# A change to a kernel

A Trainium2 kernel in raw Bass for eight cores. Each change is traced through the code before it is run; then its result is given, and at the end why.

## The inputs

From the reference program:

~~~python
kernel_name = 'mk_conv_attn_hybrid_d4_conv_nchw256_r2_7b7df3'
~~~

The reference program's inputs, by name, type and shape, before any split over the cores:

~~~text
x: float32 [4, 128, 32, 32]
L0_conv_w_qkv: float32 [384, 128]
L0_conv_b_qkv: float32 [384]
L1_conv_theta_w: float32 [64, 128]
L1_conv_theta_b: float32 [64]
L1_conv_phi_w: float32 [64, 128]
L1_conv_phi_b: float32 [64]
L1_conv_g_w: float32 [64, 128]
L1_conv_g_b: float32 [64]
L1_conv_W_w: float32 [128, 64]
L1_conv_W_b: float32 [128]
L1_conv_bn_gamma: float32 [128]
L1_conv_bn_beta: float32 [128]
L2_attn_w_qkv: float32 [128, 3072]
L2_attn_w_proj: float32 [1024, 128]
L2_attn_b_proj: float32 [128]
L2_ffn_router_w: float32 [8, 128]
L2_ffn_w1: float32 [8, 128, 128]
L2_ffn_b1: float32 [8, 128]
L2_ffn_w2: float32 [8, 128, 128]
L2_ffn_b2: float32 [8, 128]
L3_attn_W_in: float32 [584, 128]
L3_attn_conv_w: float32 [320, 4]
L3_attn_conv_b: float32 [320]
L3_attn_dt_bias: float32 [8]
L3_attn_A_log: float32 [8]
L3_attn_Dp: float32 [8]
L3_attn_gnorm_w: float32 [256]
L3_attn_norm_w: float32 [128]
L3_attn_W_out: float32 [128, 256]
L3_ffn_Wg: float32 [128, 8]
L3_ffn_bg: float32 [8]
L3_ffn_W1: float32 [8, 128, 512]
L3_ffn_b1: float32 [8, 512]
L3_ffn_W2: float32 [8, 512, 128]
L3_ffn_b2: float32 [8, 128]
~~~

## The kernel

This version passes the check below. Parts that the changes do not touch are left out, as marked.

~~~python
from contextlib import ExitStack
import concourse.bass as bass
from concourse import mybir
ALU = mybir.AluOpType
ACT = mybir.ActivationFunctionType
AX = mybir.AxisListType
F32 = mybir.dt.float32
BF16 = mybir.dt.bfloat16
F32R = mybir.dt.float32r
ds = bass.ds
CORES = 8
P = 128
B, C, HH, WW = 4, 128, 32, 32
N = HH * WW
# ... lines 15 to 28 left out
CI = 64
# ... lines 30 to 32 left out
HALF = N // 2
CL = N // P
OWN0 = CL // 2
BOTH = [slice(0, HALF), slice(HALF, N)]
OWN = [slice(HALF, N)]
E = 8
TOPK = 2
PARTS = 3
DI, DS, NH = 256, 32, 8
HD = DI // NH
CD = DI + 2 * DS
TAPS = 4
RMS_EPS = 1.1920929e-07
def wait(eng, sem, value):
    if value > 0:
        eng.wait_ge(sem, value)
class Chain:
    def __init__(self, eng, sem):
        self.eng, self.sem, self.base, self.n = eng, sem, 0, 0
    def at(self, base):
# ... lines 53 to 57 left out
def build(nc, A, out):
    ctx = ExitStack()
    with ctx:
        def sem(name):
            return ctx.enter_context(nc.semaphore(name))
        def sb(name, shape, dt=F32, where=ctx):
            return where.enter_context(nc.sbuf_tensor(name, shape, dt))
        def sb_top(name, shape, dt=F32, where=ctx):
            return where.enter_context(nc.sbuf_tensor(name, shape, dt, side="right"))
        ps = ctx.enter_context(nc.psum_tensor("ps", [P, 8, 512], F32))
        side = sb("side", [P, 2])
        ident = sb("ident", [P, P])
        identb = sb("identb", [P, P], BF16)
        eps5 = sb("eps5", [P, 1])
# ... lines 72 to 74 left out
        ones = sb("ones", [P, P])
# ... lines 76 to 84 left out
        sz = sb("sz", [P, 2, HALF], where=in_two_parts)
# ... lines 86 to 88 left out
        XN = sb("XN", [P, N])
# ... lines 90 to 94 left out
        XO = sb("XO", [P, N])
# ... lines 96 to 171 left out
        PROB_AT = [sum((i + 5) * P for i in range(s)) for s in range(5)]
        prob2 = sb_top("prob2", [P, PROB_AT[4]], where=sD)
        def prob_keys(s, first, n):
            at = PROB_AT[s % 4] + first * P
# ... lines 176 to 249 left out
        dpar = sb_top("dpar", [P, NH])
        gnw = sb_top("gnw", [P, 2])
        nw = sb_top("nw", [P, 1])
        upto = sb_top("upto", [P, P])
        after = sb_top("after", [P, P])
# ... lines 255 to 260 left out
        wzh = sb_top("wzh", [P, DI], F32R)
        wzl = sb_top("wzl", [P, DI], F32R)
        woutg = sb_top("woutg", [P, 2, P])
        moe2 = Moe("moe2", 4, OWN, [moe1])
        sE = ExitStack()
        xrh = sb("xrh", [P, 2, TAPS - 1 + HALF], F32R, where=sE)
        xrl = sb("xrl", [P, 2, TAPS - 1 + HALF], F32R, where=sE)
        small = {n: sb("ss_" + n, [P, CL, NH], where=sE) for n in
                 ("dtr", "mag", "u", "den", "s", "s2", "poly", "pos", "dt", "a", "wst")}
        ea = sb("ea", [P, NH], where=sE)
        sums = sb("sums", [P, 2, OWN0 + CL // 2, NH], where=sE)
# ... lines 272 to 288 stand in the diff
        gy, gsq, osb = dev, sq, XN[:, 0:HALF]
        sE.close()
        d_x = [sem("d_x0"), sem("d_x1")]
        d_const = sem("d_const")
        d_weights = [sem(f"d_weights{group}") for group in range(6)]
        d_out = sem("d_out")
        stage_end = sem("stage_end")
        dve_chain = sem("dve_chain")
        casts_ready, fill_done = sem("casts_ready"), sem("fill_done")
        block = ctx.enter_context(nc.Block())
        gst_ready, gst_mm, gstd_ready, xpad_ready, pj0_mm, pj0_out = (sem(n) for n in (
            "gst_ready", "gst_mm", "gstd_ready", "xpad_ready", "pj0_mm", "pj0_out"))
        qm_ready, s0_ready, sub_done, exp_done, rsum0_ready, norm0_done, upd_ready = (sem(n) for n in (
            "qm_ready", "s0_ready", "sub_done", "exp_done", "rsum0_ready", "norm0_done", "upd_ready"))
        pt_mm, pt_out, v0_mm, v0_out, pv0_done, od_out, x0_done = (sem(n) for n in (
            "pt_mm", "pt_out", "v0_mm", "v0_out", "pv0_done", "od_out", "x0_done"))
        th_mm, th_out, pg_mm, pg_out, pg_ready, gT_mm, gT_out = (sem(n) for n in (
            "th_mm", "th_out", "pg_mm", "pg_out", "pg_ready", "gT_mm", "gT_out"))
        f_mm, f_max, f_exp, rsum1_ready, p1_norm, t1_mm = (sem(n) for n in (
            "f_mm", "f_max", "f_exp", "rsum1_ready", "p1_norm", "t1_mm"))
        d_phi = [sem(f"d_phi{b}") for b in range(B)]
        p1_out = [sem("p1_out0"), sem("p1_out1")]
        wy_mm, wy_out, bstd_ready, bn_ready, bn_out = (sem(n) for n in (
            "wy_mm", "wy_out", "bstd_ready", "bn_ready", "bn_out"))
        mean_mm, sq_done, var_mm, std_done, xn_done, xh_done = (sem(n) for n in (
            "mean_mm", "sq_done", "var_mm", "std_done", "xn_done", "xh_done"))
        centre_ready = sem("centre_ready")
        rstd_ready, rb_mm, rms_std, rms_ready, rms_mm = (sem(n) for n in (
            "rstd_ready", "rb_mm", "rms_std", "rms_ready", "rms_mm"))
        w3_mm, pc_mm, pc_out, pc_low = (sem(n) for n in ("w3_mm", "pc_mm", "pc_out", "pc_low"))
        sc_mm, mx_done, ex_done, rc_done, nm_done = (sem(n) for n in ("sc_mm", "mx_done", "ex_done", "rc_done", "nm_done"))
        t_mm = [sem("t_mm0"), sem("t_mm1")]
        t_out = [sem("t_out0"), sem("t_out1")]
        t_low = [sem("t_low0"), sem("t_low1")]
        pv_mm, xo_done = sem("pv_mm"), sem("xo_done")
        w3h_ready, w3l_ready = sem("w3h_ready"), sem("w3l_ready")
        lg_mm, lsub_ready, ex_ready, wp_ready, wT_mm, wT_out = (sem(n) for n in (
            "lg_mm", "lsub_ready", "ex_ready", "wp_ready", "wT_mm", "wT_out"))
        xl_done, hw_out, hh_out, pool_chain = (sem(n) for n in ("xl_done", "hw_out", "hh_out", "pool_chain"))
        up_mm, g_out, h_out, cb_mm, cb_out, dn_mm, yw_out, xa_done, xa_start, wh_out, wl_out, b2_ready = (sem(n) for n in (
            "up_mm", "g_out", "h_out", "cb_mm", "cb_out", "dn_mm", "yw_out", "xa_done", "xa_start", "wh_out",
            "wl_out", "b2_ready"))
        xr_ready, xrh_done, xrl_done, lead_ready, wk_ready, wkh_ready, wkl_ready, cb_ready, d_cb = (sem(n) for n in (
# ... lines 332 to 343 stand in the diff
            eng.drain().then_inc(stage_end, 1)
            if meanwhile:
                meanwhile()
            eng.wait_ge(stage_end, ENGINES * (k + 1))
        W_CONST = [(ident, "ident"), (side, "side")]
        W_STAGE1 = [(w0, "w0"), (b0, "b0"), (group4, "group4"), (hmask, "hmask"),
                    (parity, "parity")]
        W_STAGE2 = [(thw, "thw"), (pgw, "pgw"), (ww[CI:2 * CI, :], "ww"), (thb, "thb"), (pgb, "pgb"), (wb, "wb"), (bng, "bng"), (self_, "sel"), (tie, "tie")]
# ... lines 352 to 369 left out
        def turns(s):
            t = tile_of(s)[2]
            return [(s % 2, 0, t + 1)] if t < 4 else [(0, 0, 4), (1, 4, t - 3)]
# ... lines 373 to 384 left out
        MADE = FIRST_MADE + [piece for s in range(TILES) for piece in made_at(s)]
# ... lines 386 to 404 left out
        def _(sp):
# ... lines 406 to 408 left out
            sp.dma_start(X[:, 0:N], A["x"][0]).then_inc(d_x[0], 16)
# ... lines 410 to 413 left out
            for b in range(1, B):
                sp.dma_start(X[:, b * N:(b + 1) * N], A["x"][b]).then_inc(d_x[1], 16)
# ... lines 416 to 436 left out
        def _(pe):
            def stage1():
# ... lines 439 to 447 left out
                def project(b, n):
                    bank = 6 + n % 2
                    kind, piece = PIECE_ORDER[n][0], int(PIECE_ORDER[n][1])
                    wait(pe, w3l_ready, 2 * (b - 1))
                    wait(pe, xpad_ready, 2 * b + (1 if kind == "q" else 2))
                    wait(pe, pj0_out, PIECES * b + n - 1)
                    if kind == "k":
                        mm = pe.matmul(ps[:, bank, 0:SIDE * WIN], w0[:, P:2 * P],
                                       xband[:, b % 2, 2 * piece, :, :].rearrange("p x y -> p (x y)"), start=True, stop=True)
                        if piece == KPIECES - 1:
                            mm = pe.matmul(ps[:, bank, SIDE * WIN:SIDE * (WIN + BS)].rearrange("p (x y) -> p x y", y=BS),
                                           w0[:, P:2 * P], xband[:, b % 2, NB - 1, :, BS:WIN], start=True, stop=True)
                    else:
                        for m in range(4):
                            mm = pe.matmul(ps[:, bank, m * P:(m + 1) * P].rearrange("p (x y) -> p x y", y=BS), w0[:, 0:P],
                                           xband[:, b % 2, 4 * piece + m, 2:2 + WW, 2:2 + BS], start=True, stop=True)
                    mm.then_inc(pj0_mm, 1)
# ... lines 465 to 534 left out
            def idle(n, bank):
                for m in range(n):
                    pe.matmul(ps[:, bank, :].rearrange("p (m q) -> p m q", q=P), identb[:], identb[:].unsqueeze(1).broadcast_to([P, 4, P]),
                              start=True, stop=True)
            def stage2(k):
# ... lines 540 to 546 left out
                def project(s):
                    wait(pe, pg_out, s - 3)
                    pe.matmul(ps[:, 2 + s % 4, :], pgw[:], X[:, s * TT:(s + 1) * TT], start=True, stop=True).then_inc(pg_mm, 1)
# ... lines 550 to 556 left out
                def scores(u):
# ... lines 558 to 561 left out
                    for i in range(2):
                        for hf, keys in enumerate((pg, phi_low)):
                            rows = slice(hf * CI, (hf + 1) * CI)
# ... lines 565 to 604 left out
            def norm(c, k, src, cols, rms=False, moe=None):
# ... lines 606 to 621 left out
                def spread(dst, inverses, i):
                    for m in range(tiles):
                        mm = pe.matmul(ps[:, dst, m * P:(m + 1) * P], inverses[:, i, m:m + 1].broadcast_to([P, P]), ident[:],
                                       start=True, stop=True)
                    return mm
# ... lines 627 to 636 left out
                if moe:
                    for i, x in enumerate(cols):
                        pe.wait_ge(xn_done, NORM_OUT[c] + i + 1)
                        for m in range(tiles):
                            at = i * tiles + m
# ... lines 642 to 647 left out
            def stage3(k):
                pe.wait_ge(w3l_ready, 4)
                pe.wait_ge(casts_ready, 3)
                def make(n):
                    kind, what, bank = MADE[n]
# ... lines 653 to 655 left out
                    if kind == "q":
                        hf, g = divmod(what, H2)
                        part, x, at = g // 4, BOTH[hf], slice(g % 4 * P, (g % 4 + 1) * P)
# ... lines 659 to 728 left out
            def experts1(m, k):
# ... lines 730 to 738 left out
                def spread(u):
                    t, e = divmod(u, E)
                    wait(pe, hw_out, u - 1)
                    if u < 2:
                        pe.wait_ge(wT_out, u + 1)
                    pe.matmul(ps[:, 6 + u % 2, :], sel[:, e, :], m.wT[:, t * TT:(t + 1) * TT], start=True, stop=True).then_inc(cb_mm, 1)
# ... lines 745 to 774 left out
            def experts2(m, k):
# ... lines 776 to 785 left out
                def spread(e):
                    wait(pe, cb_out, e - 1)
                    pe.matmul(ps[:, 6 + e % 2, :], sel[:, e, :], m.wT[:], start=True, stop=True).then_inc(cb_mm, 1)
# ... lines 789 to 813 left out
            def stage5(k):
# ... lines 815 to 820 left out
                def conv(i):
                    c, m = divmod(i, OWN0)
                    width = DI + DS if c == 0 else CD
                    if i == 0:
                        pe.wait_ge(xrl_done, 1)
                        pe.wait_ge(lead_ready, 1)
                        pe.wait_ge(wkl_ready, 1)
                        pe.wait_ge(d_cb, 16 * PARTS)
                    if i == OWN0:
                        pe.wait_ge(xrh_done, 3)
                        pe.wait_ge(xrl_done, 3)
                    wait(pe, silu_ready, i - 1)
                    dst = ps[:, 1 + i % 2, 0:width]
                    pe.matmul(dst, ones3[:], cbr[:, 0:width], start=True, stop=False)
                    for tap in range(TAPS):
                        x = slice(m * P + tap, (m + 1) * P + tap)
                        mm = in_parts(pe, dst, xrh[:, c, x], xrl[:, c, x], wkh[:, tap, 0:width], wkl[:, tap, 0:width],
                                      start=False, stop=(tap == TAPS - 1))
                    mm.then_inc(cv_mm, 1)
                def decays():
                    pe.wait_ge(a_ready, 1)
                    a = small["a"]
                    pe.matmul(ps[:, 0, 0:OWN0 * NH], upto[:], a[:, OWN0:CL, :].rearrange("p c h -> p (c h)"), start=True, stop=True)
                    pe.matmul(ps[:, 0, OWN0 * NH:2 * OWN0 * NH], ones[:], a[:, OWN0:CL, :].rearrange("p c h -> p (c h)"),
                              start=True, stop=True)
                    to_end = ps[:, 0, CL * NH:2 * CL * NH]
                    pe.matmul(to_end, after[:], a[:].rearrange("p c h -> p (c h)"), start=True, stop=False)
                    for n in range(1, OWN0):
                        mm = pe.matmul(to_end[:, 0:(OWN0 - n) * NH], ones[:], a[:, n:OWN0, :].rearrange("p c h -> p (c h)"),
                                       start=False, stop=(n == OWN0 - 1))
# ... lines 851 to 870 stand in the diff
                                h = 4 * r + q
# ... lines 872 to 974 stand in the diff
            norm(0, 2, XO, BOTH)
            stage3(3)
            norm(1, None, XO, BOTH, moe=moe1)
            experts1(moe1, 4)
            norm(2, None, XO, BOTH, rms=True)
            stage5(5)
            norm(3, None, XO, OWN, moe=moe2)
            experts2(moe2, 6)
        @block.vector
        def _(dve):
            link = Chain(dve, dve_chain)
            def stage1():
# ... lines 987 to 995 left out
                def group_vars(k, images):
# ... lines 997 to 1000 left out
                    dve.tensor_tensor(gvar[:, images], gdev[:, images], gmv[:, images, 1], ALU.add).then_inc(gst_ready, 1)
# ... lines 1002 to 1027 left out
                def invert(n):
# ... lines 1029 to 1031 left out
                    dve.reciprocal(sum0[:, n % 2, :], sum0[:, n % 2, :]).then_inc(rsum0_ready, 1)
# ... lines 1033 to 1060 left out
            def stage2(k):
# ... lines 1062 to 1108 left out
                for i in range(NB):
                    dve.wait_ge(bn_out, i * P // TT + 1)
                    x = slice(i * P, (i + 1) * P)
                    hf, part, at = i // 4, i // 2 % 2, slice(i % 2 * P, (i % 2 + 1) * P)
# ... lines 1113 to 1157 left out
            def stage3(k):
                wait_loaded(dve, 2)
                def low_piece(n):
                    kind, what, bank = MADE[n]
# ... lines 1162 to 1212 left out
            def router(m, group):
# ... lines 1214 to 1233 left out
                inverse = m.top[:].unsqueeze(2).broadcast_to([P, cl, E])
# ... lines 1235 to 1269 left out
            def experts2(m, k):
# ... lines 1271 to 1275 left out
                def weigh(e):
# ... lines 1277 to 1279 left out
                    dve.scalar_tensor_tensor(m.yw[:, e % 2, :], ps[:, 4 + e % 2, :], m.b2[:, e:e + 1], m.cb[:, e % 2, :],
                                             ALU.add, ALU.mult).then_inc(yw_out, 1)
# ... lines 1282 to 1290 left out
                dve.tensor_tensor(x, x, m.yw[:, (E - 1) % 2, :], ALU.add).then_inc(xa_done, 1)
                end_stage(dve, k)
            def conv_weights():
                wait_loaded(dve, MAMBA)
                dve.tensor_tensor(wk[:], cwb[:], wx[:].unsqueeze(1).broadcast_to([P, TAPS, CD]), ALU.mult).then_inc(wk_ready, 1)
# ... lines 1296 to 1300 left out
            def low_weights2(first, last):
                m = moe2
                for n in range(first, last):
                    e, j = divmod(n, 2)
                    l, w, h = ((m.w1l, m.w1, m.w1h), (m.w2l, m.w2, m.w2h))[j]
                    dve.wait_ge(wh_out, m.w0 + n + 1)
                    low(dve, l[:, e, :], w[:, e, :], h[:, e, :]).then_inc(wl_out, 1)
            def stage5(k):
# ... lines 1309 to 1315 left out
                link(dve.tensor_scalar(v["den"], v["u"], 2.0, None, ALU.add))
                link(dve.reciprocal(v["den"], v["den"]))
                link(dve.tensor_tensor(v["s"], v["u"], v["den"], ALU.mult))
                link(dve.tensor_tensor(v["s2"], v["s"], v["s"], ALU.mult))
                terms = 9
                link(dve.tensor_scalar(v["poly"], v["s2"], 1.0 / (2 * terms + 1), None, ALU.mult))
                for n in range(terms - 1, 0, -1):
                    link(dve.scalar_tensor_tensor(v["poly"], v["poly"], 1.0 / (2 * n + 1), v["s2"], ALU.add, ALU.mult))
                link(dve.scalar_tensor_tensor(v["poly"], v["poly"], 1.0, v["s"], ALU.add, ALU.mult))
# ... lines 1325 to 1390 stand in the diff
            norm(0, 2, XO, BOTH, XN)
            stage3(3)
            norm(1, None, XO, BOTH, XN, moe=moe1)
            experts1(moe1, 4)
            norm(2, None, XO, BOTH, xr, rms=True)
            stage5(5)
            norm(3, None, XO, OWN, XN, moe=moe2)
            experts2(moe2, 6)
        @block.scalar
        def _(act):
            def stage1():
# ... lines 1402 to 1408 left out
                def copy_piece(b, n):
                    bank = 6 + n % 2
# ... lines 1411 to 1425 left out
                def copy_probT(n):
                    wait(act, pt_mm, n + 1)
                    wait(act, pv0_done, n - 1)
                    act.activation(probT[:, n % 2, :, :].rearrange("p m q -> p (m q)"), ps[:, 2, :], ACT.Copy).then_inc(pt_out, 1)
                def exps(n):
                    wait(act, sub_done, n + 1)
                    pr = prob[:, n % 4, :, :].rearrange("p j k -> p (j k)")
                    act.activation(pr, pr, ACT.Exp).then_inc(exp_done, 1)
                def copy_values(n):
                    wait(act, v0_mm, n + 1)
                    wait(act, pv0_done, n - 1)
                    act.activation(vw[:, n % 2, :, :].rearrange("p m c -> p (m c)"), ps[:, 3, :], ACT.Copy).then_inc(v0_out, 1)
# ... lines 1438 to 1448 left out
                act.activation(identb[:], ident[:], ACT.Copy).then_inc(casts_ready, 1)
                act.activation(wmask[:], wmaskf[:], ACT.Copy).then_inc(casts_ready, 1)
                for m in range(4):
                    copy_piece(0, m)
                for n in range(GROUPS + LAG0 + 1):
# ... lines 1454 to 1465 left out
                    if n in FOLD_AT:
                        for j in range(2):
                            k = 2 * FOLD_AT.index(n) + j
                            act.wait_ge(w3_mm, k + 1)
                            act.activation(w3h[:, k, :], ps[:, 6 + j, :], ACT.Copy).then_inc(w3h_ready, 1)
# ... lines 1471 to 1474 left out
            def early_sqrt():
                act.activation(warm[:, 0:1], eps5[:], ACT.Sqrt)
            def stage2(k):
# ... lines 1478 to 1485 left out
                def exps(s):
                    act.wait_ge(f_max, s + 1)
                    wait(act, t1_mm, 2 * (s - 1))
                    wait(act, p1_norm, s - 1)
                    for t in range(4):
                        act.activation(prob1[:, s % 2, t, :], ps[:, 2 * (s % 2) + t // 2, t % 2 * MK:(t % 2 + 1) * MK], ACT.Exp,
                                       bias=negmax1[:, s % 2, t:t + 1], accum_out=sum1[:, s % 2, t:t + 1]).then_inc(f_exp, 1)
# ... lines 1493 to 1559 left out
            def high_weights2(first, last):
                m = moe2
                if first == 0:
                    wait_loaded(act, MOE2)
                for n in range(first, last):
                    e, j = divmod(n, 2)
                    w, h = ((m.w1, m.w1h), (m.w2, m.w2h))[j]
                    act.activation(h[:, e, :], w[:, e, :], ACT.Copy).then_inc(wh_out, 1)
# ... lines 1568 to 1573 left out
            def stage3(k):
                def copy_piece(n):
                    kind, what, bank = MADE[n]
# ... lines 1577 to 1584 left out
                def exps(s):
                    hf, g, t = tile_of(s)
                    wait(act, mx_done, s + 1)
                    if s >= 4:
                        for bank, first, n in turns(s - 4):
                            wait(act, t_mm[bank], turned(bank, s - 4))
                    banks = ps[:, s % 4:s % 4 + 1, :] if hf == 0 else ps[:, 2 * (s % 2):2 * (s % 2) + 2, :]
                    act.activation(prob_keys(s, 0, t + 1), banks.rearrange("p b k -> p (b k)")[:, 0:(t + 1) * P], ACT.Exp,
                                   bias=nmax2[:, s % 8:s % 8 + 1], accum_out=sum2[:, s % 4:s % 4 + 1]).then_inc(ex_done, 1)
                def copy_probT(s):
                    u, q = s // 4, slice(s % 4 * P, (s % 4 + 1) * P)
                    wait(act, pv_mm, u - 1)
                    for bank, first, n in turns(s):
                        wait(act, t_mm[bank], turned(bank, s))
                        turn = ps[:, 4 + bank, 0:n * P].rearrange("p (m q) -> p m q", q=P)
                        act.activation(pTh[:, u % 2, first:first + n, q], turn, ACT.Copy).then_inc(t_out[bank], 1)
# ... lines 1601 to 1613 left out
            def router(m):
                act.wait_ge(lsub_ready, m.n0 + 1)
                act.activation(m.ex[:], m.w[:], ACT.Exp).then_inc(ex_ready, 1)
# ... lines 1617 to 1620 left out
            def experts1(m, k):
                router(m)
                def gelu(u):
# ... lines 1624 to 1626 left out
                    act.activation(m.h[:, u % 8, :], ps[:, u % 4, :], ACT.Gelu, bias=m.b1[:, e, 0:1]).then_inc(g_out, 1)
                def high_h(u):
                    act.wait_ge(hw_out, u + 1)
                    wait(act, dn_mm, u - 3)
                    act.activation(m.hh[:, u % 4, :], m.h[:, u % 8, :], ACT.Copy).then_inc(hh_out, 1)
# ... lines 1632 to 1641 left out
            def experts2(m, k):
# ... lines 1643 to 1645 left out
                def up(j):
# ... lines 1647 to 1651 left out
                    act.activation(m.hh[:, j % 8, :], ps[:, j % 4, :], ACT.Gelu, bias=m.b1[:, e, f:f + 1]).then_inc(g_out, 1)
                def copy_spread(e):
                    act.wait_ge(cb_mm, m.u0 + e + 1)
                    wait(act, yw_out, e - 1)
                    act.activation(m.cb[:, e % 2, :], ps[:, 6 + e % 2, :], ACT.Copy).then_inc(cb_out, 1)
# ... lines 1657 to 1664 left out
            def stage5(k):
                v = {n: t[:].rearrange("p c h -> p (c h)") for n, t in small.items()}
                act.wait_ge(nm_ready, 1)
                act.activation(v["u"], v["mag"], ACT.Exp).then_inc(u_ready, 1)
                def silu(i):
                    width = DI + DS if i < OWN0 else CD
                    act.wait_ge(cv_mm, i + 1)
                    act.activation(xs[:, i, 0:width], ps[:, 1 + i % 2, 0:width], ACT.Silu).then_inc(silu_ready, 1)
                def gate(r):
                    act.wait_ge(z_mm, r + 1)
                    act.activation(sz[:, r, :], ps[:, 5, :], ACT.Silu).then_inc(sz_out, 1)
# ... lines 1676 to 1723 stand in the diff
            norm(0, 2, XO, BOTH)
            stage3(3)
            norm(1, None, XO, BOTH, moe=moe1)
            experts1(moe1, 4)
            norm(2, None, XO, BOTH, rms=True)
            stage5(5)
            norm(3, None, XO, OWN, moe=moe2)
            experts2(moe2, 6)
        @block.gpsimd
        def _(pool):
# ... lines 1734 to 1795 left out
            def experts1(m, k):
                pool.wait_ge(wp_ready, 1)
                pool.tensor_tensor(XO[:], XO[:], XN[:], ALU.add).then_inc(xa_start, 1)
# ... lines 1799 to 1804 left out
            def experts2(m, k):
                x = XO[:, m.cols[0]]
                for e in range(E - 1):
                    pool.wait_ge(yw_out, e + 1)
                    wait(pool, xa_done, e)
                    pool.tensor_tensor(x, x, m.yw[:, e % 2, :], ALU.add).then_inc(xa_done, 1)
                end_stage(pool, k)
            def stage5(k):
                for part in (xrh, xrl):
                    ins = pool.tensor_scalar(part[:, 0, 0:TAPS - 1], ident[:, 0:TAPS - 1], 0.0, None, ALU.mult)
                ins.then_inc(lead_ready, 1)
# ... lines 1816 to 1864 stand in the diff
            pool.memset(ones3[:], 1.0)
            pool.memset(rmsbias[:], RMS_EPS * 1e-5)
            pool.memset(eps5[:], 1e-5).then_inc(fill_done, 1)
            stage1()
            stage2(1)
            norm(2)
            stage3(3)
# ... lines 1872 to 1938 left out
    for core in range(CORES):
# ... lines 1940 to 1953 left out
~~~

## The check

Each version is built for the chip and then run in the instruction-level simulator with its race detector on. The run must end, and the outputs must be finite and agree with the reference within bounds. A version can fail by a data race, a semaphore race, a deadlock, NaN or inf, wrong values, a read of memory that it has not written, or a refusal by the build. The simulator fills memory that was never written with NaN and refuses most reads of bytes that still belong to an earlier tile.

## Change 1, to the kernel above

~~~diff
--- before.py
+++ after.py
@@ -272,17 +272,14 @@
         etg = sb("etg", [P, OWN0, 2, 4], where=sE)
         etc = sb("etc", [P, OWN0, 2], where=sE)
         xs = sb("xs", [P, CL, CD], where=sE)
-        au = sb("au", [P, 2, NH, P], where=sE)
-        le = sb("le", [P, 2, NH, P], where=sE)
+        le = sb("le", [P, OWN0, NH, P], where=sE)
         gm = sb("gm", [P, 2, P], where=sE)
-        mm2 = sb("mm2", [P, 2, NH, P], where=sE)
-        ce = sb("ce", [P, 2, NH, DS], where=sE)
-        bT = sb("bT", [DS, 2, P], where=sE)
-        cT = sb("cT", [DS, 2, P], where=sE)
+        ce = sb("ce", [P, OWN0, NH, DS], where=sE)
+        bcT = sb("bcT", [DS, 2, 2, P], where=sE)
         ceT = sb("ceT", [P, OWN0, 2, P], where=sE)
-        xw = sb("xw", [P, 4, DI], where=sE)
-        xdt = sb("xdt", [P, 2, DI], where=sE)
-        xd = sb("xd", [P, 2, DI], where=sE)
+        xw = sb("xw", [P, CL - 1, DI], where=sE)
+        xdt = sb("xdt", [P, OWN0, DI], where=sE)
+        xd = sb("xd", [P, OWN0, DI], where=sE)
         st = sb("st", [P, OWN0, 2, HD], where=sE)
         gstd2 = sb("gstd2", [P, OWN0], where=sE)
         yrs = sb("yrs", [P, OWN0], where=sE)
@@ -332,12 +329,13 @@
             "xr_ready", "xrh_done", "xrl_done", "lead_ready", "wk_ready", "wkh_ready", "wkl_ready", "cb_ready", "d_cb"))
         dt_mm, nm_ready, u_ready, a_ready, cum_mm, dec_ready, wst_ready = (sem(n) for n in (
             "dt_mm", "nm_ready", "u_ready", "a_ready", "cum_mm", "dec_ready", "wst_ready"))
-        cv_mm, silu_ready, z_mm, sz_out, xw_ready, ns_mm, st_ready, xd_ready, ce_ready, au_ready = (sem(n) for n in (
-            "cv_mm", "silu_ready", "z_mm", "sz_out", "xw_ready", "ns_mm", "st_ready", "xd_ready", "ce_ready", "au_ready"))
-        tb_mm, tb_out, gt_mm, gm_out, ld_mm, le_out, m_ready, yd_mm, y_out, ysq_done, wo_mm, ssq_mm = (sem(n) for n in (
-            "tb_mm", "tb_out", "gt_mm", "gm_out", "ld_mm", "le_out", "m_ready", "yd_mm", "y_out", "ysq_done", "wo_mm", "ssq_mm"))
-        ystd_ready, yrs_ready, ys_mm, osb_out, own_ready = (sem(n) for n in (
-            "ystd_ready", "yrs_ready", "ys_mm", "osb_out", "own_ready"))
+        cv_mm, silu_ready, z_mm, sz_out, xw_ready, xwv_ready, ns_mm, st_ready, xd_ready, ce_ready, au_ready = (sem(n) for n in (
+            "cv_mm", "silu_ready", "z_mm", "sz_out", "xw_ready", "xwv_ready", "ns_mm", "st_ready", "xd_ready", "ce_ready", "au_ready"))
+        tb_mm, tb_out, ct_mm, ct_out, gt_mm, gm_out, ld_mm, le_out, m_ready, yd_mm, y_out, ysq_done = (sem(n) for n in (
+            "tb_mm", "tb_out", "ct_mm", "ct_out", "gt_mm", "gm_out", "ld_mm", "le_out", "m_ready", "yd_mm", "y_out", "ysq_done"))
+        tail_mm, tail_out, yrs_ready, ys_mm, own_ready = (sem(n) for n in (
+            "tail_mm", "tail_out", "yrs_ready", "ys_mm", "own_ready"))
+        LD_BANK, Y_BANK, TAIL_BANK = (6, 1, 6, 1), (6, 3, 6, 3), (1, 2, 7, 5)
         FIRST, OTHERS = slice(0, 1), slice(1, B)
         ENGINES = 4
         def end_stage(eng, k, meanwhile=None):
@@ -851,20 +849,25 @@
                     mm.then_inc(cum_mm, 1)
                 def segment_sums(j):
                     pe.wait_ge(au_ready, j + 1)
-                    wait(pe, le_out, j)
+                    if j == 1:
+                        pe.wait_ge(silu_ready, CL)
+                    wait(pe, le_out, j - 1)
                     for g in range(2):
-                        mm = pe.matmul(ps[:, 6 + g, :], after[:], au[:, j % 2, 4 * g:4 * g + 4, :].rearrange("p h t -> p (h t)"),
+                        mm = pe.matmul(ps[:, LD_BANK[j] + g, :], after[:], le[:, j, 4 * g:4 * g + 4, :].rearrange("p h t -> p (h t)"),
                                        start=True, stop=True)
                     mm.then_inc(ld_mm, 1)
                 def gate(r):
                     if r == 0:
                         pe.wait_ge(xr_ready, 3)
+                        pe.wait_ge(xrh_done, 3)
+                        pe.wait_ge(xrl_done, 3)
                     wait(pe, sz_out, r)
                     own = slice(TAPS - 1, TAPS - 1 + HALF)
                     in_parts(pe, ps[:, 5, :], wzh[:, r * P:(r + 1) * P], wzl[:, r * P:(r + 1) * P], xrh[:, 1, own], xrl[:, 1, own])\
                         .then_inc(z_mm, 1)
                 def state_of_half():
-                    pe.wait_ge(xw_ready, OWN0)
+                    pe.wait_ge(xwv_ready, 2)
+                    pe.wait_ge(xw_ready, 2)
                     for r in range(2):
                         for i in range(OWN0):
                             for q in range(4):
@@ -872,103 +875,116 @@
                                 mm = pe.matmul(ps[q * DS:(q + 1) * DS, 0, 128 + r * HD:128 + (r + 1) * HD], xs[:, i, DI:DI + DS],
                                                xw[:, i, h * HD:(h + 1) * HD], start=(i == 0), stop=(i == OWN0 - 1))
                     mm.then_inc(ns_mm, 1)
-                def state_of_chunk(j):
-                    pe.wait_ge(xw_ready, OWN0 + j + 1)
-                    pe.wait_ge(st_ready, j + 1)
-                    for r in range(2):
-                        for q in range(4):
-                            h = 4 * r + q
-                            mm = pe.matmul(ps[q * DS:(q + 1) * DS, 0, 128 + r * HD:128 + (r + 1) * HD], xs[:, OWN0 + j, DI:DI + DS],
-                                           xw[:, j, h * HD:(h + 1) * HD], start=True, stop=True)
+                def states_of_chunks():
+                    pe.wait_ge(xw_ready, 5)
+                    pe.wait_ge(le_out, 3)
+                    for j in range(OWN0 - 1):
+                        for r in range(2):
+                            for q in range(4):
+                                h, at = 4 * r + q, (2 * j + r) * HD
+                                mm = pe.matmul(ps[q * DS:(q + 1) * DS, 7, at:at + HD], xs[:, OWN0 + j, DI:DI + DS],
+                                               xw[:, OWN0 + j, h * HD:(h + 1) * HD], start=True, stop=True)
                     mm.then_inc(ns_mm, 1)
                 def turns(j):
-                    pe.wait_ge(ce_ready, j + 1)
+                    pe.wait_ge(silu_ready, OWN0 + j + 1)
                     wait(pe, tb_out, j)
-                    pe.transpose(ps[0:2 * DS, 3, 0:P], xs[:, OWN0 + j, DI:CD], ident[:])
-                    for r in range(2):
-                        mm = pe.transpose(ps[:, 3, (r + 1) * P:(r + 2) * P], ce[:, j % 2, 4 * r:4 * r + 4, :].rearrange("p h n -> p (h n)"),
-                                          ident[:])
+                    for n in range(2):
+                        mm = pe.transpose(ps[0:DS, 3, n * P:(n + 1) * P], xs[:, OWN0 + j, DI + n * DS:DI + (n + 1) * DS], ident[:])
                     mm.then_inc(tb_mm, 1)
                 def products(j):
                     pe.wait_ge(tb_out, j + 1)
                     wait(pe, gm_out, j)
-                    pe.matmul(ps[:, 4, 0:P], bT[:, j % 2, :], cT[:, j % 2, :], start=True, stop=True).then_inc(gt_mm, 1)
+                    pe.matmul(ps[:, 4, 0:P], bcT[:, j % 2, 0, :], bcT[:, j % 2, 1, :], start=True, stop=True).then_inc(gt_mm, 1)
+                def state_turns(pair):
+                    pe.wait_ge(ce_ready, 2 * pair + 2)
+                    if pair == 0:
+                        pe.wait_ge(sz_out, 2)
+                    else:
+                        pe.wait_ge(gm_out, OWN0)
+                    for m in range(2):
+                        for r in range(2):
+                            at = (2 * m + r) * P
+                            mm = pe.transpose(ps[:, 5 - pair, at:at + P],
+                                              ce[:, 2 * pair + m, 4 * r:4 * r + 4, :].rearrange("p h n -> p (h n)"), ident[:])
+                    mm.then_inc(ct_mm, 1)
                 def outputs(j):
-                    p = j % 2
-                    pe.wait_ge(silu_ready, CL)
+                    bank = Y_BANK[j]
                     pe.wait_ge(xd_ready, j + 1)
                     pe.wait_ge(m_ready, j + 1)
                     pe.wait_ge(st_ready, j + 1)
-                    pe.wait_ge(tb_out, j + 1)
+                    pe.wait_ge(ct_out, j // 2 + 1)
+                    if j == 0:
+                        pe.wait_ge(le_out, 3)
+                    if j == 1:
+                        pe.wait_ge(tb_out, OWN0)
                     wait(pe, y_out, j - 1)
                     for r in range(2):
                         cols = slice(r * P, (r + 1) * P)
-                        pe.matmul(ps[:, 1 + p, cols], xd[:, p, cols], ident[:], start=True, stop=False)
+                        pe.matmul(ps[:, bank, cols], xd[:, j, cols], ident[:], start=True, stop=False)
                         for q in range(4):
                             h = 4 * r + q
-                            pe.matmul(ps[q * HD:(q + 1) * HD, 1 + p, cols], xdt[:, p, h * HD:(h + 1) * HD], mm2[:, p, h, :],
+                            pe.matmul(ps[q * HD:(q + 1) * HD, bank, cols], xdt[:, j, h * HD:(h + 1) * HD], le[:, j, h, :],
                                       start=False, stop=False)
                         for q in range(4):
                             rows = slice(q * DS, (q + 1) * DS)
-                            mm = pe.matmul(ps[q * HD:(q + 1) * HD, 1 + p, cols], st[rows, j, r, :], ceT[rows, j, r, :],
+                            mm = pe.matmul(ps[q * HD:(q + 1) * HD, bank, cols], st[rows, j, r, :], ceT[rows, j, r, :],
                                            start=False, stop=True)
                     mm.then_inc(yd_mm, 1)
-                def project(j):
+                def tail(j):
+                    bank = TAIL_BANK[j]
                     pe.wait_ge(y_out, j + 1)
-                    pe.wait_ge(sz_out, 2)
+                    pe.wait_ge(ysq_done, j + 1)
+                    if j == 0:
+                        pe.wait_ge(le_out, OWN0)
                     x = slice(j * P, (j + 1) * P)
                     for r in range(2):
-                        mm = pe.matmul(ps[:, 5, x], woutg[:, r, :], gy[:, r, x], start=(r == 0), stop=(r == 1))
-                    mm.then_inc(wo_mm, 1)
-                def square_sums(j):
-                    pe.wait_ge(ysq_done, j + 1)
-                    pe.wait_ge(gm_out, OWN0)
-                    x = slice(j * P, (j + 1) * P)
+                        pe.matmul(ps[:, bank, 2 * P:2 * P + 1], gsq[:, r, x], ones[:, 0:1], start=(r == 0), stop=(r == 1))
                     for r in range(2):
-                        mm = pe.matmul(ps[:, 4, P + j:P + j + 1], gsq[:, r, x], ones[:, 0:1], start=(r == 0), stop=(r == 1))
-                    mm.then_inc(ssq_mm, 1)
-                for i in range(OWN0):
+                        mm = pe.matmul(ps[:, bank, 0:P], woutg[:, r, :], gy[:, r, x], start=(r == 0), stop=(r == 1))
+                    mm.then_inc(tail_mm, 1)
+                def spread(j):
+                    pe.wait_ge(yrs_ready, j + 1)
+                    pe.wait_ge(tail_out, j + 1)
+                    pe.matmul(ps[:, TAIL_BANK[j], P:2 * P], yrs[:, j:j + 1].broadcast_to([P, P]), ident[:], start=True, stop=True)\
+                      .then_inc(ys_mm, 1)
+                for i in range(3):
                     conv(i)
+                gate(0)
+                conv(3)
+                gate(1)
                 decays()
+                conv(4)
+                conv(5)
                 segment_sums(0)
-                conv(4)
-                gate(0)
-                conv(5)
-                gate(1)
-                state_of_half()
                 turns(0)
                 conv(6)
                 products(0)
                 turns(1)
                 conv(7)
                 products(1)
+                turns(2)
                 segment_sums(1)
-                state_of_chunk(0)
-                turns(2)
+                turns(3)
                 products(2)
+                segment_sums(2)
+                state_of_half()
+                products(3)
+                segment_sums(3)
+                states_of_chunks()
+                state_turns(0)
                 outputs(0)
-                segment_sums(2)
-                state_of_chunk(1)
-                turns(3)
-                products(3)
+                state_turns(1)
                 outputs(1)
-                project(0)
-                segment_sums(3)
-                state_of_chunk(2)
-                square_sums(0)
+                tail(0)
                 outputs(2)
-                project(1)
-                square_sums(1)
+                tail(1)
+                spread(0)
                 outputs(3)
-                project(2)
-                square_sums(2)
-                project(3)
-                square_sums(3)
-                pe.wait_ge(yrs_ready, 1)
-                for j in range(OWN0):
-                    mm = pe.matmul(ps[:, 3, j * P:(j + 1) * P], yrs[:, j:j + 1].broadcast_to([P, P]), ident[:], start=True, stop=True)
-                mm.then_inc(ys_mm, 1)
-                idle(5, 0)
+                tail(2)
+                spread(1)
+                tail(3)
+                spread(2)
+                spread(3)
                 end_stage(pe, k)
             stage1()
             stage2(1)
@@ -1325,66 +1341,89 @@
                 link(dve.scalar_tensor_tensor(v["dt"], v["poly"], 2.0, v["pos"], ALU.mult, ALU.add))
                 dve.scalar_tensor_tensor(small["a"][:], small["dt"][:], -1.0,
                                          ea[:].unsqueeze(1).broadcast_to([P, CL, NH]), ALU.mult, ALU.mult).then_inc(a_ready, 1)
+                def steps(j):
+                    dve.tensor_tensor(le[:, j, :, :], upto[:].unsqueeze(1).broadcast_to([P, NH, P]),
+                                      small["a"][:, OWN0 + j, :].unsqueeze(2).broadcast_to([P, NH, P]), ALU.mult).then_inc(au_ready, 1)
                 def masked(j):
                     dve.wait_ge(gt_mm, j + 1)
                     wait(dve, m_ready, j - 1)
                     dve.tensor_tensor(gm[:, j % 2, :], ps[:, 4, 0:P], upto[:], ALU.mult).then_inc(gm_out, 1)
                 def decayed(j):
-                    p = j % 2
                     dve.wait_ge(le_out, j + 1)
                     dve.wait_ge(gm_out, j + 1)
-                    wait(dve, yd_mm, j - 1)
-                    dve.tensor_tensor(mm2[:, p, :, :], le[:, p, :, :], gm[:, p, :].unsqueeze(1).broadcast_to([P, NH, P]),
+                    dve.tensor_tensor(le[:, j, :, :], le[:, j, :, :], gm[:, j % 2, :].unsqueeze(1).broadcast_to([P, NH, P]),
                                       ALU.mult).then_inc(m_ready, 1)
+                def weigh_state(i):
+                    dve.tensor_tensor(xw[:, i, :].rearrange("p (h d) -> p h d", d=HD), xs[:, i, 0:DI].rearrange("p (h d) -> p h d", d=HD),
+                                      small["wst"][:, i, :].unsqueeze(2).broadcast_to([P, NH, HD]), ALU.mult).then_inc(xwv_ready, 1)
                 def advance(j):
-                    dve.wait_ge(ns_mm, j + 2)
                     dve.wait_ge(st_ready, j + 1)
                     for r in range(2):
                         ins = dve.scalar_tensor_tensor(st[:, j + 1, r, :], st[:, j, r, :], etc[:, j, r:r + 1],
-                                                       ps[:, 0, 128 + r * HD:128 + (r + 1) * HD], ALU.mult, ALU.add)
+                                                       ps[:, 7, (2 * j + r) * HD:(2 * j + r + 1) * HD], ALU.mult, ALU.add)
                     ins.then_inc(st_ready, 1)
                 def gated(j):
                     dve.wait_ge(yd_mm, j + 1)
                     dve.wait_ge(sz_out, 2)
                     x = slice(j * P, (j + 1) * P)
-                    dve.tensor_tensor(gy[:, :, x], ps[:, 1 + j % 2, 0:2 * P].rearrange("p (r t) -> p r t", r=2), sz[:, :, x], ALU.mult)\
+                    dve.tensor_tensor(gy[:, :, x], ps[:, Y_BANK[j], 0:2 * P].rearrange("p (r t) -> p r t", r=2), sz[:, :, x], ALU.mult)\
                        .then_inc(y_out, 1)
-                low_weights2(0, 6)
+                def inverse(j):
+                    dve.wait_ge(tail_out, j + 1)
+                    dve.reciprocal(yrs[:, j:j + 1], gstd2[:, j:j + 1]).then_inc(yrs_ready, 1)
+                def added(j):
+                    dve.wait_ge(ys_mm, j + 1)
+                    x = slice(j * P, (j + 1) * P)
+                    x_own = XO[:, HALF + j * P:HALF + (j + 1) * P]
+                    link(dve.tensor_tensor(osb[:, x], osb[:, x], ps[:, TAIL_BANK[j], P:2 * P], ALU.mult))
+                    dve.tensor_tensor(x_own, x_own, osb[:, x], ALU.add)
+                dve.wait_ge(a_ready, 1)
+                steps(0)
+                low_weights2(0, 3)
+                for j in range(1, OWN0):
+                    steps(j)
+                low_weights2(3, 6)
+                masked(0)
+                low_weights2(6, 8)
+                masked(1)
                 dve.wait_ge(dec_ready, 1)
                 dve.tensor_tensor(v["wst"], sums[:, 1, :, :].rearrange("p c h -> p (c h)"), v["dt"], ALU.mult).then_inc(wst_ready, 1)
+                dve.wait_ge(wst_ready, 1)
+                weigh_state(0)
+                weigh_state(1)
                 link(dve.tensor_tensor(etg[:], sums[:, 0, OWN0:2 * OWN0, :].rearrange("p c (r q) -> p c r q", q=4),
                                        hsel[:].unsqueeze(1).unsqueeze(1).broadcast_to([P, OWN0, 2, 4]), ALU.mult))
                 link(dve.tensor_reduce(etc[:], etg[:], AX.X, ALU.add))
-                low_weights2(6, 9)
+                decayed(0)
+                masked(2)
                 dve.wait_ge(ns_mm, 1)
                 dve.tensor_scalar(st[:, 0, :, :].rearrange("p r d -> p (r d)"), ps[:, 0, 128:128 + 2 * HD], side[:, 0:1], None, ALU.mult)\
                    .then_inc(st_ready, 1)
-                masked(0)
-                decayed(0)
-                masked(1)
-                low_weights2(9, 12)
+                decayed(1)
+                masked(3)
+                dve.wait_ge(ns_mm, 2)
                 advance(0)
-                decayed(1)
-                masked(2)
+                decayed(2)
+                advance(1)
+                decayed(3)
+                advance(2)
+                gated(0)
+                low_weights2(8, 10)
+                dve.wait_ge(own_ready, 1)
+                gated(1)
+                inverse(0)
+                low_weights2(10, 12)
+                gated(2)
+                inverse(1)
+                added(0)
                 low_weights2(12, 14)
-                gated(0)
-                advance(1)
-                decayed(2)
-                masked(3)
+                gated(3)
+                inverse(2)
+                added(1)
                 low_weights2(14, 2 * E)
-                gated(1)
-                advance(2)
-                decayed(3)
-                gated(2)
-                gated(3)
-                dve.wait_ge(ystd_ready, 1)
-                dve.reciprocal(yrs[:], gstd2[:]).then_inc(yrs_ready, 1)
-                dve.wait_ge(own_ready, 1)
-                dve.wait_ge(osb_out, 1)
-                dve.wait_ge(ys_mm, 1)
-                link(dve.tensor_tensor(osb, osb, ps[:, 3, :], ALU.mult))
-                x_own = XO[:, HALF:N]
-                dve.tensor_tensor(x_own, x_own, osb, ALU.add)
+                inverse(3)
+                added(2)
+                added(3)
                 end_stage(dve, k)
             stage1()
             stage2(1)
@@ -1676,48 +1715,58 @@
                 def copy_turns(j):
                     act.wait_ge(tb_mm, j + 1)
                     wait(act, gt_mm, j - 1)
-                    p = j % 2
-                    act.activation(bT[:, p, :], ps[0:DS, 3, 0:P], ACT.Copy)
-                    act.activation(cT[:, p, :], ps[DS:2 * DS, 3, 0:P], ACT.Copy)
-                    act.activation(ceT[:, j, :, :].rearrange("p r t -> p (r t)"), ps[:, 3, P:3 * P], ACT.Copy).then_inc(tb_out, 1)
+                    act.activation(bcT[:, j % 2, :, :].rearrange("p n t -> p (n t)"), ps[0:DS, 3, 0:2 * P], ACT.Copy).then_inc(tb_out, 1)
+                def copy_state_turns(pair):
+                    act.wait_ge(ct_mm, pair + 1)
+                    act.activation(ceT[:, 2 * pair:2 * pair + 2, :, :].rearrange("p j r t -> p (j r t)"), ps[:, 5 - pair, :], ACT.Copy)\
+                       .then_inc(ct_out, 1)
                 def exps(j):
                     act.wait_ge(ld_mm, j + 1)
-                    wait(act, m_ready, j - 1)
-                    act.activation(le[:, j % 2, :, :].rearrange("p h t -> p (h t)"), ps[:, 6:8, :].rearrange("p b t -> p (b t)"), ACT.Exp)\
+                    bank = LD_BANK[j]
+                    act.activation(le[:, j, :, :].rearrange("p h t -> p (h t)"), ps[:, bank:bank + 2, :].rearrange("p b t -> p (b t)"), ACT.Exp)\
                        .then_inc(le_out, 1)
                 def square(j):
                     act.wait_ge(y_out, j + 1)
                     x = slice(j * P, (j + 1) * P)
                     act.activation(gsq[:, :, x], gy[:, :, x], ACT.Square).then_inc(ysq_done, 1)
-                for i in range(OWN0):
+                def tail(j):
+                    bank = TAIL_BANK[j]
+                    act.wait_ge(tail_mm, j + 1)
+                    act.activation(gstd2[:, j:j + 1], ps[:, bank, 2 * P:2 * P + 1], ACT.Sqrt, bias=eps5[:], scale=1.0 / DI)
+                    act.activation(osb[:, j * P:(j + 1) * P], ps[:, bank, 0:P], ACT.Copy).then_inc(tail_out, 1)
+                for i in range(3):
                     silu(i)
                     high_weights2(2 + 2 * i, 4 + 2 * i)
+                gate(0)
+                silu(3)
+                high_weights2(8, 10)
+                gate(1)
+                silu(4)
+                high_weights2(10, 12)
+                silu(5)
+                high_weights2(12, 14)
+                copy_turns(0)
+                silu(6)
+                high_weights2(14, 2 * E)
+                copy_turns(1)
+                silu(7)
+                copy_turns(2)
                 act.wait_ge(cum_mm, 1)
                 act.activation(sums[:].rearrange("p s c h -> p (s c h)"), ps[:, 0, 0:2 * CL * NH], ACT.Exp).then_inc(dec_ready, 1)
                 exps(0)
-                silu(4)
-                gate(0)
-                silu(5)
-                gate(1)
-                copy_turns(0)
-                silu(6)
-                copy_turns(1)
-                silu(7)
+                copy_turns(3)
                 exps(1)
-                high_weights2(10, 13)
-                copy_turns(2)
                 exps(2)
-                high_weights2(13, 2 * E)
-                copy_turns(3)
+                exps(3)
+                copy_state_turns(0)
+                copy_state_turns(1)
+                early_sqrt()
                 square(0)
-                exps(3)
-                early_sqrt()
-                for j in range(1, OWN0):
-                    square(j)
-                act.wait_ge(ssq_mm, OWN0)
-                act.activation(gstd2[:], ps[:, 4, P:P + OWN0], ACT.Sqrt, bias=eps5[:], scale=1.0 / DI).then_inc(ystd_ready, 1)
-                act.wait_ge(wo_mm, OWN0)
-                act.activation(osb, ps[:, 5, :], ACT.Copy).then_inc(osb_out, 1)
+                square(1)
+                for j in range(OWN0):
+                    tail(j)
+                    if j + 2 < OWN0:
+                        square(j + 2)
                 end_stage(act, k)
             stage1()
             stage2(1)
@@ -1816,49 +1865,31 @@
                 pool.wait_ge(xr_ready, 3)
                 x_own = XO[:, HALF:N]
                 pool.tensor_tensor(x_own, x_own, XN[:, HALF:N], ALU.add).then_inc(own_ready, 1)
-                def steps(j):
-                    wait(pool, ld_mm, j - 1)
-                    pool.tensor_tensor(au[:, j % 2, :, :], upto[:].unsqueeze(1).broadcast_to([P, NH, P]),
-                                       small["a"][:, OWN0 + j, :].unsqueeze(2).broadcast_to([P, NH, P]), ALU.mult).then_inc(au_ready, 1)
                 def heads(t):
                     return t.rearrange("p (h d) -> p h d", d=HD)
                 def times(dst, i, w):
                     return pool.tensor_tensor(heads(dst), heads(xs[:, i, 0:DI]), w.unsqueeze(2).broadcast_to([P, NH, HD]), ALU.mult)
                 def weigh_state(i):
-                    pool.wait_ge(silu_ready, i + 1)
-                    if i >= OWN0:
-                        pool.wait_ge(ns_mm, 1)
-                    times(xw[:, i % 4, :], i, small["wst"][:, i, :]).then_inc(xw_ready, 1)
+                    times(xw[:, i, :], i, small["wst"][:, i, :]).then_inc(xw_ready, 1)
                 def weigh_own(j):
-                    p, i = j % 2, OWN0 + j
-                    pool.wait_ge(silu_ready, i + 1)
-                    wait(pool, yd_mm, j - 1)
-                    times(xdt[:, p, :], i, small["dt"][:, i, :])
-                    times(xd[:, p, :], i, dpar[:]).then_inc(xd_ready, 1)
+                    pool.wait_ge(silu_ready, OWN0 + j + 1)
+                    times(xdt[:, j, :], OWN0 + j, small["dt"][:, OWN0 + j, :])
+                    times(xd[:, j, :], OWN0 + j, dpar[:]).then_inc(xd_ready, 1)
                 def weigh_c(j):
-                    pool.wait_ge(silu_ready, OWN0 + j + 1)
-                    wait(pool, tb_mm, j - 1)
-                    pool.tensor_tensor(ce[:, j % 2, :, :], xs[:, OWN0 + j, DI + DS:CD].unsqueeze(1).broadcast_to([P, NH, DS]),
+                    pool.tensor_tensor(ce[:, j, :, :], xs[:, OWN0 + j, DI + DS:CD].unsqueeze(1).broadcast_to([P, NH, DS]),
                                        sums[:, 0, j, :].unsqueeze(2).broadcast_to([P, NH, DS]), ALU.mult).then_inc(ce_ready, 1)
                 pool.wait_ge(a_ready, 1)
-                steps(0)
-                steps(1)
+                for j in range(OWN0):
+                    weigh_own(j)
                 pool.wait_ge(wst_ready, 1)
-                for i in range(OWN0):
-                    weigh_state(i)
+                weigh_state(2)
+                weigh_state(3)
                 weigh_c(0)
                 weigh_c(1)
-                weigh_own(0)
-                weigh_state(4)
-                steps(2)
+                for i in range(OWN0, CL - 1):
+                    weigh_state(i)
                 weigh_c(2)
-                weigh_own(1)
-                weigh_state(5)
-                steps(3)
                 weigh_c(3)
-                weigh_own(2)
-                weigh_state(6)
-                weigh_own(3)
                 end_stage(pool, k)
             pool.memset(avg[:], 1.0 / C)
             pool.memset(ones[:], 1.0)
~~~

### Trace

1. The diff, hunk by hunk.
- Tiles: `au`, `mm2`, `bT`, `cT` go. `le`, `ce`, `xdt`, `xd` get OWN0 = 4 slots, `xw` gets 7, and `bcT` holds B and C.
- Semaphores: `xwv_ready`, `ct_mm`, `ct_out`, `tail_mm`, `tail_out` are new; `ystd_ready`, `osb_out`, `wo_mm`, `ssq_mm` go. Bank tables are LD (6,1,6,1), Y (6,3,6,3), TAIL (1,2,7,5).
- PE: new waits and banks, chunk states together in bank 7, state turns in banks 5 and 4, output tails per chunk, `idle(5, 0)` gone.
- DVE: takes `steps` and `weigh_state(0..1)`, multiplies `le` in place, finishes per chunk.
- ACT: reordered, with `copy_state_turns` and `tail`.
- Pool: loses `steps` and `weigh_state(0..1)`, and its slot waits.

2. Space. `au`+`le` were 8192+8192 B per partition and `le` is now 16384. `mm2` returns 8192. `ce` adds 2048, `xw` 3072, `xdt` and `xd` 2048 each. `bcT` is 2048, equal to `bT`+`cT`. Net growth is 1024 B. The other tiles are partly left out, so no total can be formed. Semaphores grow by one.

3. Convolution and gates. `gate(0)` now precedes `conv(3)`, so it waits `xrh_done` 3 and `xrl_done` 3 itself. Could that wait on something behind PE? ACT's printed stage5 holds no such increment, nor does DVE after `a_ready`; the producers lie in left-out earlier lines. Neither count was previously needed after a `silu` beyond 3. Bank 5 is read by ACT `gate`, and `gate(1)` waits `sz_out` 1.

4. Life of `le[:, j]`. DVE `steps(j)` writes after `dve.wait_ge(a_ready, 1)`; PE reads after `au_ready` j+1; ACT overwrites after `ld_mm` j+1; DVE `decayed(j)` waits `le_out` j+1 and `gm_out` j+1; PE `outputs(j)` waits `m_ready` j+1. Each slot is used once, so the dropped reuse waits have no target.

5. Banks of the segment sums. j=0 uses 6,7. j=1 uses 1,2, last written by `conv(6)` and `conv(7)`; `silu_ready` 8 shows ACT has read both. j=2 reuses 6,7 behind `le_out` 1, and j=3 reuses 1,2 behind `le_out` 2. These are counts for j=0 and j=1, the right previous users.

6. Bank 3 and `bcT`. `turns(j)` waits `tb_out` j. `copy_turns(2)` waits `gt_mm` 1, so `products(0)` has read slot 0; `copy_turns(3)` waits 2. Columns 0:P are B and P:2P are C, matching operands `0` and `1` of `products`. Both begin at partition 0. `products(j)` waits `gm_out` j before rewriting bank 4.

7. State weights. DVE `weigh_state(0)` has no `silu_ready` wait; are `xs[:, 0]` and `xs[:, 1]` written? `masked(1)` waited `gt_mm` 2, issued by PE after `conv(7)`, which waited `silu_ready` 6. The product also follows `dve.wait_ge(wst_ready, 1)`, needed because the Trainium skill's VectorE page says a same-engine read after write is unsafe without a wait. Pool's chunks 2..6 follow `weigh_own(3)`, which waits `silu_ready` 8. `xw_ready` reaches 2 after chunks 2 and 3 and 5 after chunk 6, as PE expects.

8. Bank 0. `decays` fills columns 0:128, ACT reads them, then `state_of_half` writes 128:192. Its `xwv_ready` 2 follows `dec_ready` 1, so the ACT read is over. No later PE write in this stage uses bank 0.

9. Bank 7. `states_of_chunks` waits `le_out` 3, the end of the j=2 read. Columns run (2j+r)*32 from 0 to 191; all groups are single matmuls, so a later `start=True` clears bits but not data, as the PSUM page of the Trainium skill states. `advance(j)` reads the same columns after `ns_mm` 2. The next write of bank 7 is `tail(2)`; `outputs(3)` before it waited `st_ready` 4, set by `advance(2)`. During the advances PE may write banks 6 and 3, not 7.

10. State turns. Pair 0 writes bank 5 behind `sz_out` 2; pair 1 writes bank 4 behind `gm_out` 4. Four 128-column turns fill one bank. ACT copies them into `ceT` slots 2*pair and 2*pair+1. `outputs(j)` waits `ct_out` 1,1,2,2. `ce` has a slot per chunk, and `ce_ready` counts 2 and 4 fit Pool's order 0,1,2,3.

11. Outputs. j=0 in bank 6 waits `le_out` 3. j=1 in bank 3 waits `tb_out` 4. j=2 waits `y_out` 1, j=3 `y_out` 2. In each half the identity matmul with `start=True` covers all quadrants first, then the others accumulate; half r=0 ends before r=1 clears the bits.

12. Tails. Bank 1 waits `le_out` 4, which also frees bank 2 for `tail(1)`. Bank 5 for `tail(3)` was freed by `ct_out` 1. The square sum in column 256 closes before the projection starts at 0:128. ACT reads both, the second read raising `tail_out`; is `gstd2` complete then? The PSUM page calls the ScalarE queue strict FIFO with updates on completion, so the earlier Sqrt is behind it. `spread(j)` waits `yrs_ready` and `tail_out` j+1 and writes 128:256. DVE reads after `ys_mm` j+1, and PE and ACT have then left that bank.

13. `added(j)`. `link` covers the product before the addition. `own_ready` 1 precedes all of them, so Pool's write of `XO` is finished. `osb` is `XN[:, 0:HALF]`, while Pool reads `XN[:, HALF:N]`. The links in this stage rise from 3 to 6; `Chain` carries `self.n`, its remaining lines are left out.

14. Waiting cycles, first part. `products(1)` needs `masked(0)`, which needs `gt_mm` 1 and weight casts up to 6, made by ACT after `silu(1)`. `turns(3)` needs `copy_turns(2)`, which needs `tb_mm` 3, already issued. `segment_sums(2)` needs `exps(0)`; its `ld_mm` 1 and `cum_mm` 1 are earlier. `state_of_half` needs DVE after `masked(1)` (`gt_mm` 2) and Pool after `silu(7)`. `products(3)` needs `gm_out` 3: `decayed(0)` and `masked(2)` use `le_out` 1 and `gt_mm` 3. DVE's wait on `ns_mm` 1 is met before `products(3)`.

15. Second part. DVE's `ns_mm` 2 needs `exps(2)` and Pool's chunk 6, neither waiting on later DVE work. `outputs(0)` needs `copy_state_turns(0)` after `exps(3)`, whose `ld_mm` 4 precedes. `tail(1)` needs `gated(1)` and `square(1)`, both before ACT `tail(0)`. `spread(0)` needs `inverse(0)`, after `gated(1)`. `gated(2)` needs `outputs(2)`, before `spread(0)`. `added(0)` needs `ys_mm` 1, then `gated(3)` feeds `tail(3)`. ACT `square(3)` follows `tail(1)`, and `tail(2)` on PE precedes `tail(3)`. `inverse(3)` needs `tail_out` 4; `added(1)` before it needs `ys_mm` 2, from `spread(1)` before `tail(3)`. No cycle.

16. Weighing. No fault stands. The riskiest new access is DVE's read of `xs` chunks 0 and 1 with no `silu_ready` wait, closed by `masked(1)`'s `dve.wait_ge(gt_mm, j + 1)`; next is `tail(2)` over the chunk states, closed by `pe.wait_ge(st_ready, j + 1)` in `outputs(3)`. The remainder is the 1024 B and the left-out lines. The forecast is a pass.

Verdict before the run: it passes the check (chance of passing: 85 in 100).

### Result

The version passed the check.

## Why change 1 passed

A near version failed with a data race:

~~~text
RaceCondition: Single-core race (core 0)
READ(ss_a) without proper synchronization with prior op WRITE(ss_a) which is DVE instruction #645, but this READ is only synchronized with DVE instructions through #644.
Prior Instruction I-5729 : DVE TensorScalarPtr wait:S[dve_chain]>=149 out=[dt.float32@ss_a_set:[[64, 128], [1, 64]]] in=[dt.float32@ss_dt_set:[[64, 128], [1, 64]], -1, dt.float32@ea_set:[[8, 128], [0, 8], [1, 8]]] op0=AluOpType.mult reverse0=False op1=AluOpType.mult reverse1=False apply_transpose=False is_tensor_scalar_addr=False is_scalar_tensor_tensor=True is_tensor_tensor_scan=False negate_second_output=False  update:S[a_ready]++1
[cut]
~~~

From that version to this one:

~~~diff
--- before.py
+++ after.py
@@ -1378,4 +1378,5 @@
                     link(dve.tensor_tensor(osb[:, x], osb[:, x], ps[:, TAIL_BANK[j], P:2 * P], ALU.mult))
                     dve.tensor_tensor(x_own, x_own, osb[:, x], ALU.add)
+                dve.wait_ge(a_ready, 1)
                 steps(0)
                 low_weights2(0, 3)
~~~

The change moves `steps` from Pool to DVE. `small["a"]` is written by a DVE `scalar_tensor_tensor` that ends in `.then_inc(a_ready, 1)`, so it does not go through `link`. The very next DVE instructions are now `steps(0)`, which read `small["a"][:, OWN0 + j, :]`. Same-queue order does not cover this: the VectorE page of the Trainium skill says that the per-op DRAIN does not make a same-engine read after write safe.

What keeps it right is `dve.wait_ge(a_ready, 1)` ahead of `steps(0)`. The near version differs by exactly that line. Its message names a read of `ss_a`, the write as DVE instruction #645 with `update:S[a_ready]++1`, and synchronization only through #644. The reading instruction is cut from the message; it is likely `steps(0)`, the first printed DVE read of `a` after the write. With the wait, the `a_ready` count of that write is met before any `steps(j)` is issued. Before the change Pool read `a` in its own `steps` behind `pool.wait_ge(a_ready, 1)`, which was the protection there.

The rule comes from both the message and the skill page. Whether a chip run without the wait would read stale values is not run.

The trace in hindsight. The forecast was right. Step 4 came nearest to the cause, with "DVE `steps(j)` writes after `dve.wait_ge(a_ready, 1)`", though it tied the wait to the write of `le` and never named the read of `small["a"]`. Step 7 stated the same-engine rule, but for `wst`.

Incomplete, step 16: "The riskiest new access is DVE's read of `xs` chunks 0 and 1". That is a ranking which no run tests, and it leaves out the new DVE read of `ss_a`, which the near run shows to rest on the `a_ready` wait alone.

False, step 13: "The links in this stage rise from 3 to 6". The stage also has the printed links of the `den`, `s` and `poly` chain, so the rise is by 3.

Incomplete, step 9: during the advances PE may also write banks 5 and 4, in `state_turns`. The point that it does not write bank 7 stands.

Steps 2, 3 and 13 rested on left-out lines: the space total, the `xrh_done` and `xrl_done` producers, and the body of `Chain`. The pass settles those doubts for the simulator and the build.

To carry over. When work that reads a tile moves onto the engine that writes it, check that a wait that covers the write, or an explicit drain, stands between the write and the first moved read, since VectorE queue order does not protect it.
